# A change to a kernel

A Trainium2 kernel in raw Bass. Each change is traced through the code before it is run; then its result is given, and at the end why.

## The inputs

From the reference program:

~~~python
kernel_name = 'mk_decoder_preln_d2_seqx_r8_7bdd04'
~~~

The reference program's inputs, by name, type and shape:

~~~text
x: float32 [2, 512, 128]
ctx_1024: float32 [2, 154, 128]
L0_attn_w_qkv: float32 [3072, 128]
L0_attn_w_out: float32 [128, 1024]
L0_xattn_Wq: float32 [128, 128]
L0_xattn_bq: float32 [128]
L0_xattn_Wk: float32 [128, 128]
L0_xattn_bk: float32 [128]
L0_xattn_Wv: float32 [128, 128]
L0_xattn_bv: float32 [128]
L0_xattn_Wo: float32 [128, 128]
L0_xattn_bo: float32 [128]
L0_ffn_w_gate: float32 [352, 128]
L0_ffn_w_up: float32 [352, 128]
L0_ffn_w_down: float32 [128, 352]
L1_attn_Wq: float32 [6, 128, 128]
L1_attn_bq: float32 [6, 128]
L1_attn_Wk: float32 [6, 128, 128]
L1_attn_bk: float32 [6, 128]
L1_attn_Wv: float32 [6, 128, 128]
L1_attn_bv: float32 [6, 128]
L1_attn_Wo: float32 [6, 128, 128]
L1_attn_bo: float32 [6, 128]
L1_attn_omega: float32 [6, 8, 8]
L1_attn_g1: float32 [6, 128]
L1_attn_be1: float32 [6, 128]
L1_attn_W1: float32 [6, 128, 512]
L1_attn_bf1: float32 [6, 512]
L1_attn_W2: float32 [6, 512, 128]
L1_attn_bf2: float32 [6, 128]
L1_attn_g2: float32 [6, 128]
L1_attn_be2: float32 [6, 128]
L1_xattn_Wq: float32 [128, 128]
L1_xattn_bq: float32 [128]
L1_xattn_Wk: float32 [128, 128]
L1_xattn_bk: float32 [128]
L1_xattn_Wv: float32 [128, 128]
L1_xattn_bv: float32 [128]
L1_xattn_Wo: float32 [128, 128]
L1_xattn_bo: float32 [128]
L1_ffn_Wqkv: float32 [6, 128, 3072]
L1_ffn_q_scale: float32 [6, 64]
L1_ffn_k_scale: float32 [6, 64]
L1_ffn_Wo: float32 [6, 1024, 128]
L1_ffn_ln_g: float32 [6, 128]
L1_ffn_ln_b: float32 [6, 128]
L1_ffn_W1: float32 [6, 128, 682]
L1_ffn_b1: float32 [6, 682]
L1_ffn_W2: float32 [6, 341, 128]
L1_ffn_b2: float32 [6, 128]
~~~

## The kernel

This version passes the check below. Parts that the changes do not touch are left out, as marked.

~~~python
import math
from contextlib import ExitStack
import concourse.bass as bass
from concourse import mybir
F32 = mybir.dt.float32
BF16 = mybir.dt.bfloat16
I32 = mybir.dt.int32
ALU = mybir.AluOpType
ACT = mybir.ActivationFunctionType
AX = mybir.AxisListType.X
B, T, C = 2, 512, 128
N = B * T
# ... lines 13 to 15 left out
H, D = 16, 64
NP = H // 2
# ... lines 18 to 23 left out
HS, DS = 16, 8
DFF = 512
LAYERS = 6
# ... lines 27 to 34 left out
    def mark(self, key=None):
        self.n += 1
        if key is not None:
            assert key not in self.seen, key
            self.seen.add(key)
            self.book[key] = self.n
        return self.sem, 1
    def at(self, key):
        return self.sem, self.book.get(key, 1)
def build(nc, A, out, book):
    nc.disable_value_cache = True
    with ExitStack() as c:
        def sb(name, shape, dt=F32):
            return c.enter_context(nc.sbuf_tensor(name, shape, dt))
        def sg(name):
            return Signal(book, name, c.enter_context(nc.semaphore(name)))
# ... lines 51 to 78 left out
        full = [sg(f"full{k}") for k in range(8)]
        free = [sg(f"free{k}") for k in range(8)]
        taken = [Signal(book, f"taken{k}", None) for k in range(8)]
        dve_step, act_step = sg("dve_step"), sg("act_step")
        first_in, second_in, third_in, stored = raw("first_in"), raw("second_in"), raw("third_in"), raw("stored")
        centred, squared, rooted, normed = sg("centred"), sg("squared"), sg("rooted"), sg("normed")
        x_new = sg("x_new")
# ... lines 86 to 91 left out
        def step(eng, sgn, ins):
            ins.then_inc(*sgn.mark(("step", sgn.n)))
            eng.wait_ge(*sgn.at(("step", sgn.n - 1)))
# ... lines 95 to 97 left out
        def norm_mean_pe(pe, key, b, bank, src, wait=()):
# ... lines 99 to 106 left out
        def norm_pe(pe, key, b, bank, src, wait=()):
# ... lines 108 to 113 left out
        def norm_mul_dve(dve, key, b, out_=None):
            dve.wait_ge(*rooted.at((key, b)))
            dve.tensor_tensor(xn[:, b, :] if out_ is None else out_, xc[:, b, :], rs[:, b, :], ALU.mult).then_inc(*normed.mark((key, b)))
        def norm_dve(dve, key, b, bank, src, out_=None):
# ... lines 118 to 123 left out
        def norm_root_act(act, key, b, bank, eps, scale=1.0):
            act.wait_ge(*full[bank].at((key, b, "var")))
            step(act, act_step, act.activation(rs[:, b, :], ps[:, bank, :], ACT.Ln, bias=eps5[:, eps:eps + 1], scale=scale))
            act.sem_inc(free[bank].mark()[0], 1)
            act.activation(rs[:, b, :], rs[:, b, :], ACT.Exp, scale=-0.5).then_inc(*rooted.mark((key, b)))
        def norm_act(act, key, b, bank, eps, scale=1.0):
            norm_sq_act(act, key, b, bank)
            norm_root_act(act, key, b, bank, eps, scale)
# ... lines 132 to 138 left out
        tab0 = ar(4, T)
        late_use = ar(4 * T + 2 * T)
        tab = late_use[:, 0:4 * T].rearrange("p (a b) -> p a b", a=4)
# ... lines 142 to 153 left out
        scl = ar(2)
# ... lines 155 to 166 left out
        high_out, rest_out, mid_out, parts_out = sg("high_out"), sg("rest_out"), sg("mid_out"), sg("parts_out")
        KW = 64 + WIN
        q_sq, k_sq, v_ready = sg("q_sq"), sg("k_sq"), sg("v_ready")
        q_part, k_part, roped, k_added = sg("q_part"), sg("k_part"), sg("roped"), sg("k_added")
        guarded, n_ready = sg("guarded"), sg("n_ready")
        q_norm, k_norm, k_raised, k_first = sg("q_norm"), sg("k_norm"), sg("k_raised"), sg("k_first")
        topped, subbed, exped, added, inverted = sg("topped"), sg("subbed"), sg("exped"), sg("added"), sg("inverted")
        scaled, turned, merged = sg("scaled"), sg("turned"), sg("merged")
        v2_in, zeroed = [raw(f"v2_in{hf}") for hf in range(2)], sg("zeroed")
        shifted = sg("shifted")
# ... lines 177 to 194 left out
        def src_of(key, b):
            return xn[:, b, :] if key == "A" else xsh[:, b, :]
# ... lines 197 to 207 left out
        def a_qk_pe(pe, key, b, p):
# ... lines 209 to 218 left out
            else:
                pe.wait_ge(*k_part.at((key, b, p - 2, 1)))
# ... lines 221 to 226 left out
        def a_proj_pe(pe, key, b, l2, hooks):
# ... lines 228 to 235 left out
            if l2:
                a_v_pe(pe, key, b, 3)
                if "up" in hooks:
                    hooks["up"]()
                a_ss_pe(pe, key, b, NP // 2 - 1)
                a_v_pe(pe, key, b, 4)
                if "down" in hooks:
                    hooks["down"]()
# ... lines 244 to 344 left out
        def a_steps_pe(pe, key, b, l2, late):
            for p in range(NP):
# ... lines 347 to 356 left out
                if p in late:
                    late[p]()
# ... lines 359 to 381 left out
        def attn_pe(pe, units, l2, hooks=lambda key, b: ({}, {})):
            a_head_pe(pe, *units[0], l2)
            for n, (key, b) in enumerate(units):
                early, late = hooks(key, b)
                a_proj_pe(pe, key, b, l2, early)
                a_steps_pe(pe, key, b, l2, late)
                a_tail_pe(pe, key, b, l2, units[n + 1] if n + 1 < len(units) else None)
        def a_v_act(act, key, b, i):
            hf, t, kv = i // NT, i % NT, V_BANK[i]
            act.wait_ge(*full[kv].at((key, b, "v", i)))
            act.activation(V[:, t, 512 * hf:512 * hf + 512], ps[:, kv, :], ACT.Copy).then_inc(*v_ready.mark((key, b, i)))
# ... lines 393 to 407 left out
        def a_proj_act(act, key, b, l2, hooks):
# ... lines 409 to 415 left out
            if l2:
                a_v_act(act, key, b, 3)
                if "up" in hooks:
                    hooks["up"]()
# ... lines 420 to 422 left out
                step(act, act_step, act.activation(rn, rn, ACT.Ln, scale=2.0 ** 20, bias=eps5[:, 7:8]))
                act.activation(rn, rn, ACT.Exp, scale=-0.5, bias=eps5[:, 3:4]).then_inc(*n_ready.mark((key, b)))
                act.wait_ge(*n_ready.at((key, b)))
                act.activation(high, rn, ACT.Copy).then_inc(*high_out.mark((key, b)))
# ... lines 427 to 432 left out
        def a_mid_act(act, key, b):
            act.wait_ge(*rest_out.at((key, b)))
            act.activation(mid, rest, ACT.Copy).then_inc(*mid_out.mark((key, b)))
        def a_k_norm_act(act, key, b, p):
# ... lines 437 to 439 left out
            act.activation(knr[:, p % 2, :], ps[:, 2, :], ACT.Copy).then_inc(*k_norm.mark((key, b, p)))
            if p == NP - 1:
                read(act, 2, k_norm, (key, b, p))
        def a_exp_act(act, key, b, p, l2):
            for h in range(2):
                i = 2 * (p % 2) + h
                act.wait_ge(*subbed.at((key, b, p, h)))
                act.activation(blocks(P[:, i, :]), shft[:, i, :].rearrange("p (j k) -> p j k", j=4), ACT.Exp,
                               scale=8.0 if l2 else D ** -0.5).then_inc(*exped.mark((key, b, p, h)))
        def a_merge_act(act, key, b, p):
            act.wait_ge(*full[6].at((key, b, "o", p)))
            act.activation(ot(key, p), ps[:, 6, :], ACT.Copy).then_inc(*merged.mark((key, b, p)))
            if p == NP - 1:
                read(act, 6, merged, (key, b, p))
        def a_turn_act(act, key, b, p):
            for h in range(2):
                act.wait_ge(*full[4 + h].at((key, b, "t", p)))
                act.activation(PT[:, 2 * (p % 2) + h, :], ps[:, 4 + h, :], ACT.Copy).then_inc(*turned.mark((key, b, p, h)))
                if p == NP - 1:
                    read(act, 4 + h, turned, (key, b, p, h))
        def a_steps_act(act, key, b, l2, late):
            for p in range(NP):
# ... lines 462 to 464 left out
                    a_v_act(act, key, b, NT + 2 + p)
                if l2 and p + 2 < NP:
                    a_k_norm_act(act, key, b, p + 2)
                a_exp_act(act, key, b, p, l2)
                if p >= 2:
                    a_merge_act(act, key, b, p - 2)
                if p >= 1:
                    a_turn_act(act, key, b, p - 1)
                if p in late:
                    late[p]()
        def a_tail_act(act, key, b, l2, nxt):
            a_merge_act(act, key, b, NP - 2)
            if nxt and l2:
                a_square_act(act, *nxt, 0)
            a_turn_act(act, key, b, NP - 1)
            if nxt and l2:
                a_square_act(act, *nxt, 1)
            if nxt and v_with(l2, 1) is not None:
                a_v_act(act, *nxt, v_with(l2, 1))
            a_merge_act(act, key, b, NP - 1)
            if nxt and l2:
                a_square_act(act, *nxt, 2)
            if nxt and v_with(l2, 2) is not None:
                a_v_act(act, *nxt, v_with(l2, 2))
        def attn_act(act, units, l2, hooks=lambda key, b: ({}, {})):
            a_head_act(act, *units[0], l2)
            for n, (key, b) in enumerate(units):
                early, late = hooks(key, b)
                a_proj_act(act, key, b, l2, early)
                a_steps_act(act, key, b, l2, late)
                a_tail_act(act, key, b, l2, units[n + 1] if n + 1 < len(units) else None)
# ... lines 496 to 501 stand in the diff
                if l2:
                    dve.wait_ge(*squared_.at((key, b, p)))
                else:
                    dve.wait_ge(*full[k].at((key, b, "qk"[w], p)))
                dve.tensor_tensor(tmp[:, i, w, :], ps[:, k, :], tb[:, 2 * w, :], ALU.mult).then_inc(*part.mark((key, b, p, 0)))
                dve.tensor_tensor(sinp[:, i, T * w:T * w + T], ps[:, k, :], tb[:, 2 * w + 1, :], ALU.mult).then_inc(*part.mark((key, b, p, 1)))
                if p >= NP - 2:
                    read(dve, k, part, (key, b, p, 1))
        def a_proj_dve(dve, key, b, l2, hooks):
            for p in range(2, NP):
                a_rope_dve(dve, key, b, p, l2)
                if p in hooks:
                    hooks[p]()
        def a_q_norm_dve(dve, key, b, p):
            dve.wait_ge(*roped.at((key, b, p)))
            dve.wait_ge(*full[3].at((key, b, "spread", p)))
            dve.tensor_tensor(Q[:, p, :], Q[:, p, :], ps[:, 3, :], ALU.mult).then_inc(*q_norm.mark((key, b, p)))
            if p == NP - 1:
                read(dve, 3, q_norm, (key, b, p))
            if p < FIRST:
                dve.wait_ge(*k_added.at((key, b, p)))
                dve.wait_ge(*full[2].at((key, b, "spread", p)))
                dve.tensor_tensor(KT[:, p, :], KT[:, p, :], ps[:, 2, :], ALU.mult).then_inc(*k_first.mark((key, b, p)))
        def a_rest_dve(dve, key, b):
            dve.wait_ge(*high_out.at((key, b)))
            dve.scalar_tensor_tensor(rest, high, eps5[:, 8:9], rn, ALU.mult, ALU.add).then_inc(*rest_out.mark((key, b)))
        def a_parts_dve(dve, key, b):
            dve.wait_ge(*mid_out.at((key, b)))
            dve.wait_ge(*rest_out.at((key, b)))
            dve.scalar_tensor_tensor(three_parts, mid, eps5[:, 9:10], rest, ALU.mult, ALU.add).then_inc(*parts_out.mark((key, b)))
        def a_sum_dve(dve, key, b, p, l2):
            i, g = p % 3, 2 * (p % 2)
            if l2:
                dve.wait_ge(*exped.at((key, b, p, 1)))
                dve.tensor_reduce(nm[:, i, 8:16].rearrange("p (h j) -> p h j", h=2),
                                  P[:, g:g + 2, :].rearrange("p h (j k) -> p h j k", j=4)[:, :, :, 0:KW], AX, ALU.add).then_inc(*added.mark((key, b, p, 1)))
            else:
                for h in range(2):
                    dve.wait_ge(*exped.at((key, b, p, h)))
                    dve.tensor_reduce(nm[:, i, 8 + 4 * h:12 + 4 * h], blocks(P[:, g + h, :]), AX, ALU.add).then_inc(*added.mark((key, b, p, h)))
            dve.wait_ge(*added.at((key, b, p, 1)))
            dve.reciprocal(nm[:, i, 16:24], nm[:, i, 8:16]).then_inc(*inverted.mark((key, b, p)))
        def a_top_dve(dve, key, b, p):
            s4 = lambda h: ps[:, h, 0:4 * KW].rearrange("p (j k) -> p j k", j=4)
            i = p % 3
            for h in range(2):
                dve.wait_ge(*full[h].at((key, b, "s", p)))
                dve.tensor_reduce(nm[:, i, 4 * h:4 * h + 4], s4(h), AX, ALU.max).then_inc(*topped.mark((key, b, p, h)))
            for h in range(2):
                dve.wait_ge(*topped.at((key, b, p, h)))
                dve.tensor_tensor(shft[:, 2 * (p % 2) + h, :].rearrange("p (j k) -> p j k", j=4), s4(h),
                                  nm[:, i, 4 * h:4 * h + 4].unsqueeze(2).to_broadcast([128, 4, KW]), ALU.subtract)\
                    .then_inc(*subbed.mark((key, b, p, h)))
            if p == NP - 1:
                for h in range(2):
                    read(dve, h, subbed, (key, b, p, h))
        def attn_dve(dve, units, l2, hooks=lambda key, b: ({}, {})):
            for p in range(2):
                a_rope_dve(dve, *units[0], p, l2)
            for n, (key, b) in enumerate(units):
                early, late = hooks(key, b)
                a_proj_dve(dve, key, b, l2, early)
                if l2:
# ... lines 565 to 570 stand in the diff
                        a_q_norm_dve(dve, key, b, p + 1)
                    a_sum_dve(dve, key, b, p, l2)
                    if p in late:
                        late[p]()
                if n + 1 < len(units):
                    for p in range(2):
                        a_rope_dve(dve, *units[n + 1], p, l2)
                dve.wait_ge(*full[Y].at((key, b, "y")))
                dve.tensor_tensor(x[:, T * b:T * b + T], x[:, T * b:T * b + T], ps[:, Y, :], ALU.add)\
                    .then_inc(*x_new.mark((key, b)))
                read(dve, Y, x_new, (key, b))
                if NP + 2 in late:
                    late[NP + 2]()
        def a_k_raise_pool(pool, key, b, p):
            pool.wait_ge(*k_norm.at((key, b, p)))
            pool.wait_ge(*k_added.at((key, b, p)))
            pool.tensor_tensor(KT[:, p, :], KT[:, p, :], knr[:, p % 2, :], ALU.mult).then_inc(*k_raised.mark((key, b, p)))
        def attn_pool(pool, units, l2):
            for key, b in units:
                for p in range(NP):
                    i = slot(b, p)
                    swap_wait(pool, key, b, p)
                    pool.tensor_tensor(Q[:, p, :], tmp[:, i, 0, :], swp[:, i, 0:T], ALU.add).then_inc(*roped.mark((key, b, p)))
                    pool.tensor_tensor(KT[:, p, :], tmp[:, i, 1, :], swp[:, i, T:2 * T], ALU.add).then_inc(*k_added.mark((key, b, p)))
                if l2:
                    a_k_raise_pool(pool, key, b, 1)
                    a_k_raise_pool(pool, key, b, 2)
                for p in range(NP):
                    pool.wait_ge(*inverted.at((key, b, p)))
                    for h in range(2):
                        v = blocks(P[:, 2 * (p % 2) + h, :])
# ... lines 602 to 616 left out
        def attn_sp(sp, key, b, l2, loads=None):
            for p in range(NP):
                i = slot(b, p)
                sp.wait_ge(*k_part.at((key, b, p, 1)))
# ... lines 621 to 628 left out
        moved, fwo_in, fw_in = raw("moved"), raw("fwo_in"), raw("fw_in")
# ... lines 630 to 634 left out
        def src_ready(pe, key, b):
            if key == "A":
                pe.wait_ge(*normed.at(("A1", b)))
            else:
                pe.wait_ge(moved, B * key[1] + b + 1)
                pe.wait_ge(fw_in, 16 * (key[1] + 1))
        cols = lambda b: slice(T * b, T * b + T)
# ... lines 642 to 690 left out
        VR = a3(4, 32)
# ... lines 692 to 697 left out
        q_ready, k_ready, vv_ready = sg("q_ready"), sg("k_ready"), sg("vv_ready")
        picked, b_exp, b_prob, b_turn, b_ctx = sg("picked"), sg("b_exp"), sg("b_prob"), sg("b_turn"), sg("b_ctx")
        b_score, b_top, b_neg, b_inv = sg("b_score"), sg("b_top"), sg("b_neg"), sg("b_inv")
        b_normed = sg("b_normed")
        w_scaled, q4, q4_w, turned4, expg, hgate = sg("w_scaled"), sg("q4"), sg("q4_w"), sg("turned4"), sg("expg"), sg("hgate")
        h_gated, sil_step, pool_step = sg("h_gated"), sg("sil_step"), sg("pool_step")
        kb_ready, e_max, e_neg, e_exp, e_used = sg("kb_ready"), sg("e_max"), sg("e_neg"), sg("e_exp"), sg("e_used")
        e_inv, e_norm = sg("e_inv"), sg("e_norm")
# ... lines 706 to 717 left out
        def qkv_act(act, key, b, bias):
# ... lines 719 to 725 left out
            act.activation(VE.rearrange("p c (i w) -> p c i w", w=40)[:, :, :, 0:DS],
                           ps[:, 2, 0:128].rearrange("p (c i d) -> p c i d", c=4, i=4), ACT.Copy)
            for i in range(4):
                rows = slice(32 * i, 32 * i + 32)
                ins = act.activation(VR[rows, :, DS * i:DS * i + DS],
                                     ps[rows, 2, 128:256].rearrange("p (c w) -> p c w", c=4)[:, :, DS * i:DS * i + DS],
                                     ACT.Copy, scale=rem_in[rows, 0:1])
            ins.then_inc(*vv_ready.mark((key, b)))
# ... lines 734 to 738 left out
        def out_dve(dve, key, b, bias, bank=3):
            dve.wait_ge(*full[bank].at((key, b, "y")))
            dve.scalar_tensor_tensor(x[:, cols(b)], ps[:, bank, :], bias, x[:, cols(b)], ALU.add, ALU.add)\
                .then_inc(*x_new.mark((key, b)))
            read(dve, bank, x_new, (key, b))
# ... lines 744 to 785 left out
        def b_pe(pe):
            b_qkv_pe(pe, 0)
            b_score_pe(pe, 0)
            norm_pe(pe, "B1", 1, 7, x[:, cols(1)], (x_new.at(("A", 1)),))
# ... lines 790 to 792 left out
            for n in range(TILES + 1):
                if n == TILES - 1:
                    norm_mean_pe(pe, "C1", 0, 4, x[:, cols(0)], (x_new.at(("B", 0)),))
# ... lines 796 to 804 left out
        def b_qkv_act(act, b):
# ... lines 806 to 812 left out
            act.activation(vtB[0:SH, b, :, :], ps[0:SH, 6, 0:256].rearrange("p (a c) -> p a c", a=2), ACT.Copy).then_inc(*vv_ready.mark(("B", b)))
            read(act, 6, vv_ready, ("B", b))
        def b_score_act(act, b):
            for i, k in enumerate((4, 5)):
                act.wait_ge(*full[k].at(("B", b, "s", i)))
                n = NT * b + 2 * i
                act.activation(sc_[:, n:n + 2, :], ps[:, k, :].rearrange("p (j k) -> p j k", j=2)[:, :, 0:S], ACT.Copy).then_inc(*b_score.mark((b, i)))
                read(act, k, b_score, (b, i))
        def b_exp_act(act, n):
            act.wait_ge(*b_top.at(n))
            act.activation(m8[:, n, 32:33], m8[:, n, 0:1], ACT.Copy, scale=-C ** -0.5).then_inc(*b_neg.mark(n))
            act.wait_ge(*b_neg.at(n))
            act.activation(pe_[:, n, :], sc_[:, n, :], ACT.Exp, bias=m8[:, n, 32:33], scale=C ** -0.5)
            act.wait_ge(*picked.at(n))
            act.activation(pr_[:, n, :], rem[:, n, :], ACT.Exp, bias=m8[:, n, 32:33], scale=C ** -0.5).then_inc(*b_exp.mark(n))
        def b_turn_act(act, n):
            k = 6 + n % 2
            act.wait_ge(*full[k].at(("B", n, "t")))
            act.activation(pt2[0:SH, n % 2, :], ps[0:SH, k, 0:256], ACT.Copy).then_inc(*b_turn.mark(n))
            read(act, k, b_turn, n)
        def b_inv_act(act, b):
            act.wait_ge(*full[B_DEN[b]].at(("B", b, "o")))
            step(act, act_step, act.activation(rdB[:, b, :], ps[:, B_DEN[b], :], ACT.Ln, scale=128.0))
            act.sem_inc(free[B_DEN[b]].mark()[0], 1)
            act.activation(rdB[:, b, :], rdB[:, b, :], ACT.Exp, scale=-1.0).then_inc(*b_inv.mark(b))
# ... lines 838 to 861 left out
        def b_top_dve(dve, n):
            dve.wait_ge(*b_score.at((n // NT, n % NT // 2)))
            for r in range(TOPK // 8):
# ... lines 865 to 868 left out
                else:
                    step(dve, dve_step, dve.max(m, src))
                if r < TOPK // 8 - 1:
                    step(dve, dve_step, dve.match_replace(rem[:, n, :], m, src, -3e38))
# ... lines 873 to 879 left out
        def b_dve(dve):
            norm_sub_dve(dve, "B1", 1, 7, x[:, cols(1)])
# ... lines 882 to 889 left out
            norm_sub_dve(dve, "C1", 0, 4, x[:, cols(0)])
# ... lines 891 to 901 left out
        def fp4_scale(dve, src, nb, sb_):
            sca, inv = sb_[:, 0, 0:nb], sb_[:, 1, 0:nb]
            step(dve, dve_step, dve.tensor_reduce(inv, src, AX, ALU.max, apply_absolute_value=True))
            step(dve, dve_step, dve.tensor_scalar(sca, inv, 1 / 6, 1e-12, ALU.mult, ALU.max))
            step(dve, dve_step, dve.reciprocal(inv, sca))
            return dve.tensor_scalar(inv, inv, 1.0 - 2.0 ** -23, None, ALU.mult)
        def fp4_round(eng, sgn, src, nb, sb_, va, vu, dst):
            n = nb * FB
            a_, u_ = va[:, 0:n], vu[:, 0:n]
            step(eng, sgn, eng.tensor_tensor(blocks_of(va, n), src, wide(sb_[:, 1, :], nb), ALU.mult))
            step(eng, sgn, eng.tensor_scalar(u_.bitcast(I32), a_.bitcast(I32), EXPONENT, None, ALU.bitwise_and))
            step(eng, sgn, eng.tensor_scalar(u_, u_, 1.0, ROUND, ALU.max, ALU.mult))
            step(eng, sgn, eng.tensor_tensor(a_, a_, u_, ALU.add))
            step(eng, sgn, eng.tensor_tensor(a_, a_, u_, ALU.subtract))
            return eng.tensor_tensor(dst, blocks_of(va, n), wide(sb_[:, 0, :], nb), ALU.mult)
        Wv = lambda: blocks_of(wa, 70 * FB)
        def w_scale_dve(dve):
            dve.wait_ge(third_in, 16 * THIRD)
            step(dve, dve_step, fp4_scale(dve, Cw, 70, wb))
        def w_spread_dve(dve):
            step(dve, dve_step, dve.tensor_tensor(Wv(), Cw, wide(wb[:, 1, :], 70), ALU.mult))
        def w_unit_dve(dve):
            step(dve, dve_step, dve.tensor_scalar(wu.bitcast(I32), wa.bitcast(I32), EXPONENT, None, ALU.bitwise_and))
            step(dve, dve_step, dve.tensor_scalar(wu, wu, 1.0, ROUND, ALU.max, ALU.mult))
        def w_add_dve(dve):
            step(dve, dve_step, dve.tensor_tensor(wa, wa, wu, ALU.add))
        def w_subtract_dve(dve):
            step(dve, dve_step, dve.tensor_tensor(wa, wa, wu, ALU.subtract))
# ... lines 930 to 944 left out
        def c_w_act(act):
            for j, dst in enumerate((gT, uT)):
                act.wait_ge(*full[j].at(("C", "w", j)))
                act.activation(dst, ps[:, j, 0:I0], ACT.Copy).then_inc(*turned4.mark(("w", j)))
                read(act, j, turned4, ("w", j))
            act.wait_ge(*full[2].at(("C", "w", 2)))
            step(act, act_step, act.activation(dT[:, 0:2, :], ps[:, 2, 0:256].rearrange("p (a b) -> p a b", a=2), ACT.Copy))
            act.activation(dT[0:96, 2, :], ps[0:96, 2, 256:384], ACT.Copy).then_inc(*turned4.mark(("w", 2)))
# ... lines 953 to 959 left out
        def c_pe(pe):
            c_xn_pe(pe, 0)
            norm_pe(pe, "C1", 1, 7, x[:, cols(1)], (x_new.at(("B", 1)),))
# ... lines 963 to 993 left out
        def c_silu_act(act, b, half):
# ... lines 995 to 1001 left out
            step(act, sil_step, act.activation(e_, gate, ACT.Exp, scale=-1.0))
            step(act, sil_step, act.activation(e_, e_, ACT.Ln, bias=1.0))
            act.activation(e_, e_, ACT.Exp, scale=-1.0).then_inc(*expg.mark((b, half)))
        def c_act(act):
            norm_act(act, "C1", 1, 7, 0)
            for b in range(B):
                act.wait_ge(*full[2].at(("C", b, "xt")))
                act.activation(xqT[:, b, :], ps[:, 2, :], ACT.Copy).then_inc(*turned4.mark(("x", b)))
# ... lines 1010 to 1012 left out
            for b in range(B):
                for t in range(NT):
                    k = t % 2
                    act.wait_ge(*full[k].at(("C", b, "h", t)))
                    step(act, act_step, act.activation(hT[:, 0:2, 128 * t:128 * t + 128],
                                                       ps[:, k, 0:256].rearrange("p (a b) -> p a b", a=2), ACT.Copy))
                    act.activation(hT[0:96, 2, 128 * t:128 * t + 128], ps[0:96, k, 256:384], ACT.Copy).then_inc(*turned4.mark(("h", b, t)))
                    read(act, k, turned4, ("h", b, t))
        def c_x_dve(dve, b):
            src = ps[:, b, :].rearrange("p (a b) -> p a b", b=FB)
            dve.wait_ge(*full[b].at(("C", b, "x")))
            step(dve, dve_step, fp4_scale(dve, src, 32, qb))
# ... lines 1025 to 1027 left out
        def c_h_dve(dve, b):
            for half in range(2):
# ... lines 1030 to 1032 left out
                gate, up = (ps[:, 4:6, 0:I0], ps[:, 6:8, 0:I0]) if half == 0 else (ps[:, 0:2, 0:I0], ps[:, 2:4, 0:I0])
# ... lines 1034 to 1040 left out
                dve.tensor_tensor(h_, h_, up, ALU.mult).then_inc(*hgate.mark((b, half)))
# ... lines 1042 to 1044 left out
        def c_hq_dve(dve, b):
            v = blocks_of(hq[:, b, :], NT * I0)
            step(dve, dve_step, fp4_scale(dve, v, NT * I0 // FB, qb))
            fp4_round(dve, dve_step, v, NT * I0 // FB, qb, qa, qu, v).then_inc(*q4.mark(("h", b)))
            dve.wait_ge(*q4.at(("h", b)))
        def c_out_dve(dve, b):
            dve.wait_ge(*full[3].at(("C", b, "y")))
            dve.tensor_tensor(x[:, cols(b)], x[:, cols(b)], ps[:, 3, :], ALU.add).then_inc(*x_new.mark(("C", b)))
            read(dve, 3, x_new, ("C", b))
        def c_dve(dve):
            norm_sub_dve(dve, "C1", 1, 7, x[:, cols(1)])
# ... lines 1056 to 1120 left out
        def e_pe(pe, before):
            for b in range(B):
                norm_pe(pe, "E1", b, b, x[:, cols(b)], wait=(x_new.at((before, b)),))
# ... lines 1124 to 1135 left out
        def e_act(act):
            for b in range(B):
                norm_act(act, "E1", b, b, 0)
            for b in range(B):
                qkv_act(act, "E", b, Eb)
                act.wait_ge(*full[0].at(("E", b, "max")))
                act.activation(mT, ps[:, 0, :], ACT.Copy, scale=-1.0).then_inc(*e_neg.mark(b))
                read(act, 0, e_neg, b)
                for i in range(5):
# ... lines 1145 to 1148 left out
                    for c_ in range(4):
                        k = e_bank(i, c_)
                        act.wait_ge(*full[k].at(("E", b, "s", i, c_)))
                        act.activation(PT_[:, 4 * (i % 2) + c_, :], ps[:, k, :], ACT.Exp, scale=DS ** -0.5).then_inc(*e_exp.mark((b, i, c_)))
# ... lines 1153 to 1155 left out
        def e_dve(dve):
            dve.wait_ge(*x_new.at(("D", 1)))
            step(dve, dve_step, dve.memset(mx, 0.0))
            dve.memset(VE, 0.0)
            dve.memset(VR, 0.0).then_inc(*vv_one.mark("zero"))
            for b in range(B):
                norm_dve(dve, "E1", b, b, x[:, cols(b)])
# ... lines 1163 to 1181 left out
        vv_one = sg("vv_one")
# ... lines 1183 to 1212 left out
        om_ready, d_q, d_k, d_v, d_sq = sg("om_ready"), sg("d_q"), sg("d_k"), sg("d_v"), sg("d_sq")
        phi, ktok, own_only, state, masked, d_norm = sg("phi"), sg("ktok"), sg("own_only"), sg("state"), sg("masked"), sg("d_norm")
        summed, den_copied = sg("summed"), sg("den_copied")
        affine, relued = sg("affine"), sg("relued")
        wo_centred, w2_centred, bias_centred, d_inverted = sg("wo_centred"), sg("w2_centred"), sg("bias_centred"), sg("d_inverted")
# ... lines 1218 to 1221 left out
        HALVES = B * LAYERS
# ... lines 1223 to 1237 left out
        def d_qk_pe(pe, l, b):
            pe.wait_ge(qkv_in, (l + 1) * QKV_DMA)
            o_wait(pe, l, b)
            for j in range(2):
                scored(pe, l, b, j)
                pe.matmul(ps[:, j, :], Dw[:, j, :], o[:, cols(b)], start=True, stop=True).then_inc(*full[j].mark(("D", l, b, "qk", j)))
# ... lines 1244 to 1333 left out
        def d_out_pe(pe, l, c_):
            if B * l + c_ >= 1:
                pe.wait_ge(*rooted.at(("D2", *before(l, c_))))
            pe.matmul(ps[:, 4, :], centre_m[:, :], o[:, cols(c_)], start=True, stop=False)
# ... lines 1338 to 1407 left out
        def d_pe(pe):
            for b in range(B):
                norm_pe(pe, "D0", b, b, x[:, cols(b)], wait=(x_new.at(("C", b)),))
# ... lines 1411 to 1433 left out
        def d_den_act(act, l, b):
# ... lines 1435 to 1437 left out
            act.activation(recd[:, b, :], recd[:, b, :], ACT.Exp, scale=-1.0).then_inc(*d_inverted.mark((l, b)))
# ... lines 1439 to 1441 left out
        def d_rsqrt_act(act, key, l, c_, bank):
            act.wait_ge(*full[bank].at((key, l, c_, "var")))
            step(act, act_step, act.activation(rs[:, c_, :], ps[:, bank, :], ACT.Ln, bias=eps5[:, 0:1]))
            act.activation(rs[:, c_, :], rs[:, c_, :], ACT.Exp, scale=-0.5).then_inc(*rooted.mark((key, l, c_)))
        def d_h1_act(act, l, c_):
            ff_wait(act, l)
            act.wait_ge(*normed.at(("D1", l, c_)))
            act.activation(h1[:, c_, :], xn[:, c_, :], ACT.Identity, bias=Db[:, l % 2, 2:3], scale=Db[:, l % 2, 1:2]).then_inc(*affine.mark((l, c_)))
        def d_o_act(act, l, c_):
            act.wait_ge(*normed.at(("D2", l, c_)))
            act.activation(o[:, cols(c_)], xn[:, c_, :], ACT.Identity, bias=Db[:, l % 2, 4:5], scale=Db[:, l % 2, 3:4]).then_inc(o_ready, 1)
# ... lines 1453 to 1500 left out
        def d_sum_dve(dve, l, b, g):
            dve.wait_ge(*phi.at((l, b, 1, g)))
            dve.wait_ge(*full[6 + g].at(("D", l, b, "kt", g)))
            step(dve, dve_step, dve.tensor_tensor_scan(dsq[:, b, g, :], Kz[:, b, 2 * g, :], Kz[:, b, 2 * g + 1, :], 0.0, ALU.add, ALU.add))
            ins = dve.tensor_tensor(dsq[:, b, g, :], dsq[:, b, g, :], Qf[:, b, g, :], ALU.mult)
            if g == 1:
                ins.then_inc(*summed.mark((l, b)))
# ... lines 1508 to 1532 left out
        def d_wo_dve(dve, l):
# ... lines 1534 to 1536 left out
            step(dve, dve_step, dve.tensor_reduce(Dmean[:, 0:4], W2l, AX, ALU.add))
            step(dve, dve_step, dve.tensor_scalar(Dmean, Dmean, 1.0 / C, None, ALU.mult))
# ... lines 1539 to 1544 left out
        def d_om_dve(dve, l):
# ... lines 1546 to 1548 left out
            step(dve, dve_step, dve.tensor_scalar(Dqk[:, 2:4], Dqk[:, 0:2], DS ** -0.25, None, ALU.mult))
# ... lines 1550 to 1554 left out
        def d_dve_half(dve, h):
# ... lines 1556 to 1582 left out
            if hd:
                d_mask_dve(dve, *hd, 3)
                if hd[1] == 1 and hd[0] + 1 < LAYERS:
                    d_om_dve(dve, hd[0] + 1)
        def d_dve(dve):
            step(dve, dve_step, dve.memset(Vz, 0.0))
            step(dve, dve_step, dve.memset(den_eps, 1e-6))
            for b in range(B):
                norm_dve(dve, "D0", b, b, x[:, cols(b)], out_=o[:, cols(b)])
# ... lines 1592 to 1596 left out
                d_dve_half(dve, h)
            for b in range(B):
                o_wait(dve, LAYERS, b)
                dve.tensor_tensor(x[:, cols(b)], x[:, cols(b)], o[:, cols(b)], ALU.add).then_inc(*x_new.mark(("D", b)))
            for k in range(8):
                dve.sem_inc(free[k].mark()[0], 1)
        def qkv_weights(sp, l):
            rows = slice(128 * l, 128 * l + 128)
            for dst, src in ((Dw.rearrange("p a b -> p (a b)"), A["D_w"][rows, 0:3 * C]), (Dqk[:, 0:2], A["D_qk"][rows, :]), (omr, A["D_om"][rows, :]),
                             (bv, A["D_bv"][rows, :])):
                sp.dma_start(dst, src).then_inc(qkv_in, 16)
        def ff_weights_d(sp, l):
            rows, i = slice(128 * l, 128 * l + 128), l % 2
            for dst, src in ((DWo[:, i, :], A["D_w"][rows, 3 * C:4 * C]), (Db[:, i, :], A["D_b"][rows, :]), (DW1[:, i, :], A["D_w1"][rows, :]),
                             (DW2[:, 4 * i:4 * i + 4, :].rearrange("p a b -> p (a b)"), A["D_w2"][rows, :])):
                sp.dma_start(dst, src).then_inc(ff_in[i], 16)
        def d_sp(sp):
            sp.wait_ge(*x_new.at(("C", 1)))
            qkv_weights(sp, 0)
            sp.dma_start(OmS, A["OmS"]).then_inc(d_const, 16)
            sp.dma_start(Bn, A["Bn"]).then_inc(d_const, 16)
            sp.dma_start(own, A["own"]).then_inc(d_const, 16)
            sp.dma_start(centre_m, A["centre_m"]).then_inc(d_const, 16)
            ff_weights_d(sp, 0)
            ff_weights_d(sp, 1)
            for l in range(LAYERS - 1):
                sp.wait_ge(*d_v.at((l, 1)))
                sp.wait_ge(*om_ready.at(l))
                qkv_weights(sp, l + 1)
                if 0 < l:
                    sp.wait_ge(o_ready, B * l + B)
# ... lines 1628 to 1634 stand in the diff
        fsq, frs, fxn = xc[:, 0, :], rs[:, 0, :], xc[:, 1, :]
        fg = (fix[:, N:N + T], fsq)
        centre_f = fix[:, N + T:N + T + 128]
        fh = fix[:, N + T + 128:N + 4 * T + 128].rearrange("p (i t) -> p i t", i=3)
        def f_ff_wait(eng, l):
            eng.wait_ge(ff_in_, F_FF * (l + 1))
        def f_centre_pe(pe, l, b):
            pe.wait_ge(*shifted.at((l, b)))
            take(pe, 6)
            pe.matmul(ps[:, 6, :], centre_f, xsh[:, b, :], start=True, stop=True).then_inc(*full[6].mark(("F1", l, b, "xc")))
        def f_var_pe(pe, l, b):
            pe.wait_ge(*squared.at(("F1", l, b)))
            take(pe, 7)
            pe.matmul(ps[:, 7, :], mean_m[:, :], fsq, start=True, stop=True).then_inc(*full[7].mark(("F1", l, b, "var")))
        def f_up_pe(pe, l, b, i):
            c0, m = DIC[i]
            if i == 0:
                f_ff_wait(pe, l)
                pe.wait_ge(*affine.at(("F", l, b)))
            take(pe, 6)
            pe.matmul(ps[0:m, 6, :], W1[:, DI + c0:DI + c0 + m], fxn, start=True, stop=True).then_inc(*full[6].mark(("F", l, b, "gate", i)))
            take(pe, 7)
            pe.matmul(ps[0:m, 7, :], W1[:, c0:c0 + m], fxn, start=True, stop=True).then_inc(*full[7].mark(("F", l, b, "up", i)))
        def f_down_pe(pe, l, b):
            take(pe, Y)
            for i, (c0, m) in enumerate(DIC):
                pe.wait_ge(*f_mul.at((l, b, i)))
                last = pe.matmul(ps[:, Y, :], W2[0:m, i, :], fh[0:m, i, :], start=i == 0, stop=i == 2)
            last.then_inc(*full[Y].mark(("F", l, b, "f2")))
        def f_before(l, b):
            return (l, b - 1) if b else (l - 1, B - 1) if l else None
        def f_pe_hooks(pe, key, b):
# ... lines 1667 to 1669 left out
            return ({3: lambda: f_centre_pe(pe, *u), 4: lambda: f_var_pe(pe, *u), 6: lambda: f_up_pe(pe, *u, 0), 7: lambda: f_up_pe(pe, *u, 1),
                     "up": lambda: f_up_pe(pe, *u, 2), "down": lambda: f_down_pe(pe, *u)}, {})
        F_UNITS = [(("F", l), b) for l in range(LAYERS) for b in range(B)]
        def f_pe(pe):
            for b in range(B):
                norm_pe(pe, "F0", b, b, x[:, cols(b)], wait=(x_new.at(("E", b)),))
            pe.wait_ge(f_const, 80)
            attn_pe(pe, F_UNITS, True, lambda key, b: f_pe_hooks(pe, key, b))
            u = (LAYERS - 1, B - 1)
            f_centre_pe(pe, *u)
            f_var_pe(pe, *u)
            for i in range(3):
                f_up_pe(pe, *u, i)
            f_down_pe(pe, *u)
        def f_square_act(act, l, b):
            act.wait_ge(*full[6].at(("F1", l, b, "xc")))
            act.activation(fsq, ps[:, 6, :], ACT.Square).then_inc(*squared.mark(("F1", l, b)))
        def f_root_act(act, l, b):
            act.wait_ge(*full[7].at(("F1", l, b, "var")))
            act.activation(frs, ps[:, 7, :], ACT.Ln, bias=eps5[:, 0:1]).then_inc(*f_log.mark((l, b)))
            read(act, 7, f_log, (l, b))
            act.activation(frs, frs, ACT.Exp, scale=-0.5).then_inc(*rooted.mark(("F1", l, b)))
        f_log = sg("f_log")
        def f_xn_act(act, l, b):
            f_ff_wait(act, l)
            act.wait_ge(*normed.at(("F1", l, b)))
            act.activation(fxn, fxn, ACT.Identity, bias=lng[:, 1:2], scale=lng[:, 0:1]).then_inc(*affine.mark(("F", l, b)))
        def f_gelu_act(act, l, b, i):
            m = DIC[i][1]
            act.wait_ge(*full[6].at(("F", l, b, "gate", i)))
            if i == 2:
                act.wait_ge(*f_mul.at((l, b, 0)))
            act.activation(fg[i % 2][0:m, :], ps[0:m, 6, :], ACT.Gelu, bias=b1[0:m, 3 + i:4 + i]).then_inc(*gg.mark((l, b, i)))
# ... lines 1703 to 1717 stand in the diff
            f_exp_table(act)
            attn_act(act, F_UNITS, True, lambda key, b: f_act_hooks(act, key, b))
            u = (LAYERS - 1, B - 1)
            f_square_act(act, *u)
            f_root_act(act, *u)
            f_xn_act(act, *u)
            for i in range(3):
                f_gelu_act(act, *u, i)
        def shift_dve(dve, b, done):
            step(dve, dve_step, dve.tensor_copy(xsh[0:64, b, :], x[0:64, cols(b)]))
            dve.tensor_copy(xsh[64:128, b, 1:T], x[64:128, T * b:T * b + T - 1]).then_inc(*done)
        def f_shift_dve(dve, l, b):
            dve.wait_ge(*x_new.at((("F", l), b)))
            shift_dve(dve, b, shifted.mark((l, b)))
        def f_scale_dve(dve, l, b):
            dve.wait_ge(*rooted.at(("F1", l, b)))
            dve.tensor_tensor(fxn, ps[:, 6, :], frs, ALU.mult).then_inc(*normed.mark(("F1", l, b)))
            read(dve, 6, normed, ("F1", l, b))
        def f_mul_dve(dve, l, b, i):
            m = DIC[i][1]
            dve.wait_ge(*full[7].at(("F", l, b, "up", i)))
            dve.wait_ge(*gg.at((l, b, i)))
            dve.scalar_tensor_tensor(fh[0:m, i, :], ps[0:m, 7, :], b1[0:m, i:i + 1], fg[i % 2][0:m, :], ALU.add, ALU.mult).then_inc(*f_mul.mark((l, b, i)))
            read(dve, 7, f_mul, (l, b, i))
        def f_add_dve(dve, l, b):
            dve.wait_ge(*full[Y].at(("F", l, b, "f2")))
            dve.scalar_tensor_tensor(x[:, cols(b)], ps[:, Y, :], lng[:, 2:3], x[:, cols(b)], ALU.add, ALU.add).then_inc(*x_new.mark(("Ff", l, b)))
            read(dve, Y, x_new, ("Ff", l, b))
        def f_tab_dve(dve, l):
# ... lines 1747 to 1754 stand in the diff
            early, late = {}, {}
# ... lines 1756 to 1769 stand in the diff
            step(dve, dve_step, dve.memset(xsh[:, :, :], 0.0))
            step(dve, dve_step, dve.memset(P, 0.0))
            step(dve, dve_step, dve.memset(V2, 0.0))
            for b in range(B):
                norm_dve(dve, "F0", b, b, x[:, cols(b)])
                dve.tensor_copy(aside[:, b, :], x[:, cols(b)]).then_inc(*x_new.mark(("aside", b)))
                dve.wait_ge(*x_new.at(("aside", b)))
                dve.wait_ge(*normed.at(("F0", b)))
                dve.tensor_copy(x[:, cols(b)], xn[:, b, :]).then_inc(*x_new.mark(("F0", b)))
                dve.wait_ge(*x_new.at(("F0", b)))
            for b in range(B):
                shift_dve(dve, b, (moved, 1))
            dve.wait_ge(f_const, 80)
            f_tab_dve(dve, 0)
            attn_dve(dve, F_UNITS, True, lambda key, b: f_dve_hooks(dve, key, b))
            u = (LAYERS - 1, B - 1)
            f_scale_dve(dve, *u)
            for i in range(3):
                f_mul_dve(dve, *u, i)
            f_add_dve(dve, *u)
            dve.wait_ge(*x_new.at(("Ff", *u)))
            for b in range(B):
                dve.tensor_tensor(x[:, cols(b)], x[:, cols(b)], aside[:, b, :], ALU.add).then_inc(*x_new.mark(("F_end", b)))
        def f_pool(pool):
            attn_pool(pool, F_UNITS, True)
        def of_layer(name, l):
            return A[name][128 * l:128 * l + 128, :]
        def f_w_sp(sp, l):
            sp.dma_start(Wqkv.rearrange("p a b -> p (a b)"), of_layer("F_w", l)).then_inc(fw_in, 16)
            sp.dma_start(scl, of_layer("F_scl", l)).then_inc(scl_in, 16)
        def f_wo_sp(sp, l):
            sp.dma_start(Wo.rearrange("p a b -> p (a b)"), of_layer("F_wo", l)).then_inc(fwo_in, 16)
        def f_ff_sp(sp, l):
            for dst, name in ((W1, "F_w1"), (W2.rearrange("p a b -> p (a b)"), "F_w2"), (b1, "F_b1"), (lng[:, 0:2], "F_ln"), (lng[:, 2:3], "F_b2")):
                sp.dma_start(dst, of_layer(name, l)).then_inc(ff_in_, 16)
        def f_wo_next_sp(sp, l):
            sp.wait_ge(*x_new.at((("F", l - 1), B - 1)))
            f_wo_sp(sp, l)
        def f_sp(sp):
            sp.wait_ge(*x_new.at(("E", 1)))
            for dst, name in ((tab0, "tabF"), (ssel, "ssel"), (spr, "spr"), (sprb, "sprb"), (centre_f, "centre_m")):
                sp.dma_start(dst, A[name]).then_inc(f_const, 16)
            f_w_sp(sp, 0)
            f_wo_sp(sp, 0)
            f_ff_sp(sp, 0)
            for l in range(LAYERS):
                attn_sp(sp, ("F", l), 0, True, (lambda: f_wo_next_sp(sp, l)) if l > 0 else None)
                if l > 0:
                    sp.wait_ge(*x_new.at(("Ff", l - 1, B - 1)))
# ... lines 1819 to 1825 stand in the diff
        first = ((x[:, :], "x"), (mean_m[:, :], "mean_m"), (eps5[:, :], "eps5"))
        second = ((ident[:, :], "ident"), (identb[:, :], "identb"), (band[:, :, :], "band"), (bandw[:, :], "bandw"), (tab0, "tab0"), (Wqkv, "A_w"))
        third = ((Wo, "A_wo"), (ctxT, "ctx"), (Bw, "B_w"), (Bb, "B_b"), (Ew, "E_w"), (Eb, "E_b"), (hmask, "hmask"), (rem_in, "rem_in"), (ones_m, "ones_m"), (ones_r, "ones_r"), (sel, "sel"), (Cw, "C_w"), (tri, "tri"))
        assert len(third) == THIRD
        @block.sync
        def _(sp):
            for parts, sem in ((first, first_in), (second, second_in), (third, third_in)):
                for dst, name in parts:
                    sp.dma_start(dst, A[name]).then_inc(sem, 16)
            sp.wait_ge(*zeroed.at("A"))
            for b in range(B):
                attn_sp(sp, "A", b, False)
            d_sp(sp)
            f_sp(sp)
            sp.wait_ge(*x_new.at(("F_end", 1)))
            sp.dma_start(out, x[:, :]).then_inc(stored, 16)
            sp.wait_ge(stored, 16)
        @block.tensor
        def _(pe):
            pe.wait_ge(first_in, 16 * len(first))
            for b in range(B):
                norm_pe(pe, "A1", b, b, x[:, cols(b)])
            pe.wait_ge(second_in, 16 * len(second))
            attn_pe(pe, A_UNITS, False, lambda key, b: ({}, {} if b == 0 else {
                1: lambda: norm_mean_pe(pe, "B1", 0, 3, x[:, cols(0)], (x_new.at(("A", 0)),)), 3: lambda: norm_var_pe(pe, "B1", 0, 3)}))
            b_pe(pe)
            c_pe(pe)
            d_pe(pe)
            e_pe(pe, "D")
            f_pe(pe)
        @block.scalar
        def _(act):
# ... lines 1858 to 1872 left out
        def _(dve):
            dve.wait_ge(first_in, 16 * len(first))
            for b in range(B):
                norm_dve(dve, "A1", b, b, x[:, cols(b)])
            dve.wait_ge(second_in, 16 * len(second))
            attn_dve(dve, A_UNITS, False, lambda key, b: ({}, {5: lambda: w_scale_dve(dve), 7: lambda: w_spread_dve(dve)} if b == 0 else {
                0: lambda: w_unit_dve(dve), 1: lambda: w_add_dve(dve), 2: lambda: norm_sub_dve(dve, "B1", 0, 3, x[:, cols(0)]),
# ... lines 1880 to 1900 left out
def more(a, f, np):
# ... lines 1902 to 1913 left out
    for j, n in enumerate(("gate", "up")):
# ... lines 1915 to 1923 left out
    L = LAYERS
# ... lines 1925 to 1955 left out
def kernel(**inp):
# ... lines 1957 to 1987 left out
    a["tab0"] = np.stack([cos2, sin2, cos2, sin2], 1).astype(np.float32)
# ... lines 1989 to 2008 left out
~~~

## The check

Each version is built for the chip and then run in the instruction-level simulator with its race detector on. The run must end, and the outputs must be finite and agree with the reference within bounds. A version can fail by a data race, a semaphore race, a deadlock, NaN or inf, wrong values, a read of memory that it has not written, or a refusal by the build. The simulator fills memory that was never written with NaN and refuses most reads of bytes that still belong to an earlier tile.

## Change 1, to the kernel above

~~~diff
--- before.py
+++ after.py
@@ -496,6 +496,8 @@
         def a_rope_dve(dve, key, b, p, l2):
             tb = tab if l2 else tab0
             i, n = slot(b, p), NP * b + p - 3
+            if l2 and n == -3 and key[1] > 0:
+                dve.wait_ge(*tab_made.at((key[1], 1)))
             if n >= 0:
                 dve.wait_ge(*k_added.at((key, n // NP, n % NP)))
             for w, (k, part, squared_) in enumerate(((p % 2, q_part, q_sq), (2 + p % 2, k_part, k_sq))):
@@ -565,6 +567,8 @@
                     a_rest_dve(dve, key, b)
                     a_q_norm_dve(dve, key, b, 0)
                     a_parts_dve(dve, key, b)
+                if "down" in early:
+                    early["down"]()
                 for p in range(NP):
                     a_top_dve(dve, key, b, p)
                     if l2 and p + 1 < NP:
@@ -1628,7 +1632,7 @@
                     ff_weights_d(sp, l + 1)
         gg, f_mul = sg("gg"), sg("f_mul")
         f_const, scl_in, ff_in_ = raw("f_const"), raw("scl_in"), raw("ff_in_")
-        tab_made = sg("tab_made")
+        tab_made, tab_first = sg("tab_made"), sg("tab_first")
         F_FF = 5 * 16
         xsh = sb("xsh", [128, B, T])
         aside = fix[:, 0:N].rearrange("p (b t) -> p b t", b=B)
@@ -1703,15 +1707,28 @@
             read(act, 6, gg, (l, b, i))
         def f_exp_table(act):
             act.preload_act_table_set("natural_log_exp_and_others")
+        def f_move_act(act, l, b):
+            act.wait_ge(*x_new.at(("Ff", l, b)))
+            step(act, act_step, act.activation(xsh[0:64, b, :], x[0:64, cols(b)], ACT.Copy))
+            act.activation(xsh[64:128, b, 1:T], x[64:128, T * b:T * b + T - 1], ACT.Copy).then_inc(moved, 1)
+        def f_tab_act(act, l, i):
+            act.wait_ge(scl_in, 16 * (l + 1))
+            act.wait_ge(*k_part.at((("F", l - 1), B - 1, NP - 1, 1)))
+            for j in (2 * i, 2 * i + 1):
+                ins = act.activation(tab[:, j, :], tab0[:, j, :], ACT.Copy, scale=scl[:, i:i + 1])
+            ins.then_inc(*tab_made.mark((l, i)))
         def f_act_hooks(act, key, b):
             u = f_before(key[1], b)
             if u is None:
                 return {}, {}
+            l, late = key[1], {3: lambda: f_move_act(act, *u)}
+            if b == B - 1 and l + 1 < LAYERS:
+                late[4], late[5] = lambda: f_tab_act(act, l + 1, 0), lambda: f_tab_act(act, l + 1, 1)
             def last():
                 f_gelu_act(act, *u, 2)
                 f_exp_table(act)
             return ({3: lambda: f_square_act(act, *u), 4: lambda: f_root_act(act, *u), 5: lambda: f_xn_act(act, *u), 6: lambda: f_gelu_act(act, *u, 0),
-                     7: lambda: f_gelu_act(act, *u, 1), "up": last}, {})
+                     7: lambda: f_gelu_act(act, *u, 1), "up": last}, late)
         def f_act(act):
             for b in range(B):
                 norm_act(act, "F0", b, b, 0)
@@ -1747,8 +1764,8 @@
             dve.wait_ge(scl_in, 16 * (l + 1))
             for j in range(4):
                 ins = dve.tensor_scalar(tab[:, j, :], tab0[:, j, :], scl[:, j // 2:j // 2 + 1], None, ALU.mult)
-            ins.then_inc(*tab_made.mark(l))
-            dve.wait_ge(*tab_made.at(l))
+            ins.then_inc(*tab_first.mark(l))
+            dve.wait_ge(*tab_first.at(l))
         def f_dve_hooks(dve, key, b):
             l = key[1]
             u = f_before(l, b)
@@ -1756,14 +1773,9 @@
             def multiply():
                 f_mul_dve(dve, *u, 1)
                 f_mul_dve(dve, *u, 2)
-            def move():
-                dve.wait_ge(*x_new.at(("Ff", *u)))
-                shift_dve(dve, u[1], (moved, 1))
             if u is not None:
-                early = {4: lambda: f_scale_dve(dve, *u), 6: lambda: f_mul_dve(dve, *u, 0), 7: multiply}
-                late[1], late[3] = lambda: f_add_dve(dve, *u), move
-            if b == B - 1 and l + 1 < LAYERS:
-                late[5] = lambda: f_tab_dve(dve, l + 1)
+                early = {4: lambda: f_scale_dve(dve, *u), 6: lambda: f_mul_dve(dve, *u, 0), 7: multiply,
+                         "down": lambda: f_add_dve(dve, *u)}
             late[NP + 2] = lambda: f_shift_dve(dve, l, b)
             return early, late
         def f_dve(dve):
@@ -1819,7 +1831,7 @@
                     f_ff_sp(sp, l)
                 attn_sp(sp, ("F", l), 1, True)
                 if l + 1 < LAYERS:
-                    sp.wait_ge(*tab_made.at(l))
+                    sp.wait_ge(*(tab_made.at((l, 1)) if l else tab_first.at(0)))
                     f_w_sp(sp, l + 1)
         A_UNITS = [("A", b) for b in range(B)]
         block = c.enter_context(nc.Block())
~~~

### Trace

1. The diff, in order.
 - `a_rope_dve`: a DVE wait on `tab_made` (key[1], 1) when `n == -3` and the layer is above 0.
 - `attn_dve`: an `early["down"]` hook before the step loop.
 - A new semaphore, `tab_first`.
 - `f_move_act`: ACT reads `x`, writes `xsh`, increments `moved`.
 - `f_tab_act`: ACT reads `tab0` and `scl`, writes `tab`, marks `tab_made` (l, i).
 - `f_act_hooks`: late hooks at steps 3, 4 and 5.
 - `f_tab_dve`: now marks `tab_first`.
 - `f_dve_hooks`: `f_add_dve` goes from step 1 to "down"; the move and the table leave DVE.
 - SP: waits `tab_first` for layer 0, otherwise `tab_made` (l, 1).

2. Table values. `f_tab_dve(dve, 0)` writes four planes with scale column `j // 2`. `f_tab_act(l, i)` writes planes 2i and 2i+1 with `scl[:, i:i + 1]`: i=0 gives planes 0,1 with column 0, i=1 gives planes 2,3 with column 1. The mapping is the same. Copy with a per-partition scale is legal on ACT; the Trainium skill's ScalarE page gives scale as an immediate or a [128,1] pointer. `tab`, `tab0` and `scl` are all in SBUF.

3. Is the table complete before the first rope of a new layer? That rope is reached in the tail of unit (l-1, 1), with b=0, p=0, so n = 0+0-3 = -3 and the wait applies. Layer 1 marks (1,0)=1 and (1,1)=2; layer 5 marks (5,0)=9 and (5,1)=10. The wait names the second mark of its layer. One queue makes all the marks, and the Trainium skill says ScalarE is strict FIFO. The unmarked first plane of each pair is an earlier ACT instruction before the marked one. The p=1 rope and all later ones come after on DVE. For b=1, n is at least 5, when the layer's table is already in place. Layer 0 skips the wait, but DVE waits `tab_first.at(0)` inside `f_tab_dve`. Closed.

4. Can ACT overwrite `tab` while DVE still reads the old one? Hook 4 in unit (l, 1) calls `f_tab_act(l + 1, …)`, which waits `k_part.at((("F", l), 1, 7, 1))`. That mark sits on the last rope instruction of the layer, which reads plane 3; the other rope reads precede it on DVE. The next layer's ropes stop at the new wait. For layer 0 the earlier DVE writes of `tab` also precede that mark. WAR and WAW are both ordered.

5. `tab0` and `scl`. ACT does not wait `f_const`, but DVE waits `f_const, 80` before its ropes, and ACT waits on a rope mark, so the load is ordered. For `scl`, layer m is loaded as the (m+1)-th 16 and the wait is `16 * (m + 1)`. The next load comes after SP has waited `tab_made.at((l, 1))`, or `tab_first.at(0)` for l=0, that is, after the last read of the previous scale. In layer 0: load 1 reaches 16, DVE reads, `tab_first`, load 2 reaches 32, ACT reads it in unit (0,1). In layer 4: SP waits (4,1)=8 and loads layer 5. Closed by the SP line.

6. Could ACT at step 4 wait for `scl_in` in a cycle? SP issues `f_w_sp(l + 1)` after `attn_sp(("F", l), 1)`. The printed wait there is `k_part` for p=0..7, from the projection phase; lines 621 to 628 are left out, so their waits cannot be read. `tab_made` (l,1) comes from the previous layer. ACT has by then issued its V copies and exponentials through step 4. Nothing printed makes SP need ACT step 5 or later. DVE's new wait in the tail needs ACT steps 4 and 5, which do not need the `y` addition that follows those ropes. No cycle appears.

7. `f_add_dve` moved forward. It waits `full[Y]` of ("F", l, b, "f2"). PE makes that in its "down" hook, inside `a_proj_pe`, before `a_steps_pe`. `f_down_pe` needs `f_mul` 0, 1, 2, which DVE issues at hooks 6 and 7, ahead of `a_rest_dve`. Multiplication 2 needs PE "up" and ACT `last`, also in the projection phase. DVE's `a_q_norm_dve(…, 0)` now stands before the add, and waits on PE's spread; PE's `f_down` does not need q_norm, so whichever side of it the spread stands on, no loop forms. The scores that the first `a_top_dve` needs are produced by PE independently of the add.

8. Bank Y. The sequence of takes on PE is unchanged, and DVE's reads of y and f2 from it remain in the order y(previous), f2, y(current). The add only releases the bank earlier. Whether `V_BANK` contains Y is left out; PE's `take` still gates each refill. The add's `x` operand was written by the previous unit's DVE add, whose `x_new` is waited in `f_shift_dve` before this unit. `lng` and `b1` are reloaded only after SP waits `x_new.at(("Ff", l - 1, B - 1))`, so `lng[:, 2:3]` stays valid during the read.

9. `moved` counts. DVE makes 1 and 2 at the start. Unit (0,1) on ACT handles u=(0,0) and makes 3; unit (1,0) handles (0,1) and makes 4; unit (5,1) handles (5,0) and makes 13. PE needs `B * key[1] + b + 1`: layer 1 gives 3 and 4, layer 5 gives 11 and 12. Can ACT's increment stand in for DVE's? `f_move_act` waits `x_new` Ff, marked by DVE after both starting shifts, and that result depends on them. Increments 2 and 3 are ordered, so each wait is met by one set.

10. Writes of `xsh[:, b, :]` by ACT. Earlier readers are the projections and `f_centre_pe` of u. The centre matmul leads through variance, scale, up and down to Ff, which ACT waits for; the projections precede it on PE. The preceding DVE shift reaches PE through `shifted`. The first ACT copy is awaited by `step`, the second carries `moved`, and column 0 of partitions 64 to 127 keeps its memset zero. In the next layer PE waits `moved`, and DVE's later shift of the same half depends on that layer's PE output. RAW, WAR and WAW are ordered.

11. Does ACT's new read of `x` race with a DVE write? Meanwhile the current unit's `y` add touches the other half: u=(l, b-1) or (l-1, 1). The next write of the same half follows PE's `full[Y]`, which came from projections behind `moved`. For u=(5,0) no PE wait follows; but the final `F_end` add waits Ff (5,1), which depends on `gg` marks from ACT instructions issued after the copy on its FIFO. Thus even the last move is ordered.

12. Small items. Copy is in every activation set per the Trainium skill, so the exp tables survive hooks 3 to 5. The lambdas hold `l` and `u` per call. Unit (0,0) returns empty hooks. `a_steps_act` runs `late[p]` for p=3,4,5. Keys of `tab_made` are unique, and `tab_first` is marked once. The semaphores cannot be totalled from the printed lines, but the growth is one.

13. Forecast. No value changes and every moved access has an order. The riskiest new access is ACT overwriting `tab` beside DVE's ropes; it is closed by `act.wait_ge(*k_part.at((("F", l - 1), B - 1, NP - 1, 1)))` on one side and the `tab_made` wait in `a_rope_dve` on the other. The remaining doubt is in the unprinted SP waits. A pass is expected.

Verdict before the run: it passes the check (chance of passing: 88 in 100).

### Result

The version passed the check. It also gave the right result on a Trainium2 chip.

## Why change 1 passed

A near version deadlocked:

~~~text
DeadlockException: Deadlock detected!
simulate(): machine quiescent with 42 timeline(s) still parked — deadlock:
  core 0 I-13964: parked on SemWait { wait: SyncWait { sync_type: semaphore, id: 100, ant_name: Some("full0"), wait_mode: sem_ge_imm, wait_value: Some(127), wait_reg: None }, receive_overhead_ns: 8 }
  core 0 I-18308: parked on SemWait { wait: SyncWait { sync_type: semaphore, id: 221, ant_name: Some("tab_made"), wait_mode: sem_ge_imm, wait_value: Some(11), wait_reg: None }, receive_overhead_ns: 11 }
[cut]
~~~

From that version to this one:

~~~diff
--- before.py
+++ after.py
@@ -497,5 +497,5 @@
             tb = tab if l2 else tab0
             i, n = slot(b, p), NP * b + p - 3
-            if l2 and n == -3:
+            if l2 and n == -3 and key[1] > 0:
                 dve.wait_ge(*tab_made.at((key[1], 1)))
             if n >= 0:
@@ -1633,5 +1633,5 @@
         gg, f_mul = sg("gg"), sg("f_mul")
         f_const, scl_in, ff_in_ = raw("f_const"), raw("scl_in"), raw("ff_in_")
-        tab_made = sg("tab_made")
+        tab_made, tab_first = sg("tab_made"), sg("tab_first")
         F_FF = 5 * 16
         xsh = sb("xsh", [128, B, T])
@@ -1765,6 +1765,6 @@
             for j in range(4):
                 ins = dve.tensor_scalar(tab[:, j, :], tab0[:, j, :], scl[:, j // 2:j // 2 + 1], None, ALU.mult)
-            ins.then_inc(*tab_made.mark((l, 1)))
-            dve.wait_ge(*tab_made.at((l, 1)))
+            ins.then_inc(*tab_first.mark(l))
+            dve.wait_ge(*tab_first.at(l))
         def f_dve_hooks(dve, key, b):
             l = key[1]
@@ -1832,5 +1832,5 @@
                 attn_sp(sp, ("F", l), 1, True)
                 if l + 1 < LAYERS:
-                    sp.wait_ge(*tab_made.at((l, 1)))
+                    sp.wait_ge(*(tab_made.at((l, 1)) if l else tab_first.at(0)))
                     f_w_sp(sp, l + 1)
         A_UNITS = [("A", b) for b in range(B)]
~~~

The order of the table marks could most easily have broken. Two engines now build `tab`: DVE for layer 0, ACT for layers 1 to 5. `mark` numbers increments in tracing order (`self.n += 1`), while a wait compares the semaphore's running count. The code decides the rule: a numbered wait stands for the mark it names if the increments are ordered, so that they must arrive as they were numbered, and need not otherwise.

The near version let DVE mark `tab_made` too, with `tab_made.mark((l, 1))`. The scalar block is printed before the vector body, so ACT's ten marks took 1 to 10 and DVE's layer-0 mark took 11. At run time DVE's increment came first and brought the count to 1, then `dve.wait_ge(*tab_made.at((l, 1)))` asked for 11. ACT's increments need layer-0 ropes, which DVE issues after that wait. The message shows `tab_made` parked at 11. The instruction is likely this wait, since it precedes the ropes; the message names no line. The `full0` wait at 127 is likely downstream.

Here `ins.then_inc(*tab_first.mark(l))` gives DVE its own semaphore, and SP uses `tab_first.at(0)` for layer 0. `key[1] > 0` matters as well: no (0, 1) mark exists now, so `book.get(key, 1)` would ask for 1, an ACT increment behind those ropes (not run).

The trace in hindsight. The forecast was right. Step 3 decided it: "One queue makes all the marks", with layer 1 at 1 and 2 and layer 5 at 9 and 10. Recounted, that is ten ACT marks, and layer 0 is covered by `tab_first`. The `moved` counts of step 9 (2 starting shifts plus 11 moves, 13) also hold. The trace did not say that `mark` counts in tracing order across engines, which is why the second semaphore is needed. The result settles, for the simulator, step 6's doubt about SP lines left out and step 8's about `V_BANK`; step 12's semaphore total is settled by the build.

To carry over. When part of a semaphore's work moves to another engine and wait values come from a count kept while tracing, check that all marks are numbered in the order in which they will fire, and that no wait names a key that is no longer marked.
